# A change to a kernel

A Trainium2 kernel in Tile for eight cores. Each change is traced through the code before it is run; then its result is given, and at the end why.

## The inputs

From the reference program:

~~~python
kernel_name = 'mk_seq_postln_d1_jaxref_r8_cc7ee3'
~~~

The reference program's inputs, by name, type and shape, before any split over the cores:

~~~text
L0_attn_x: bfloat16 [4, 1024, 128]
L0_attn_Wq: bfloat16 [128, 128]
L0_attn_bq: bfloat16 [128]
L0_attn_Wk: bfloat16 [128, 128]
L0_attn_bk: bfloat16 [128]
L0_attn_Wv: bfloat16 [128, 128]
L0_attn_bv: bfloat16 [128]
L0_attn_Wo: bfloat16 [128, 128]
L0_attn_bo: bfloat16 [128]
L0_attn_phase_modulators: bfloat16 [16, 16]
L0_attn_interference_weights: bfloat16 [16]
L0_ffn_router_w: bfloat16 [128, 9]
L0_ffn_router_b: bfloat16 [9]
L0_ffn_w1: bfloat16 [8, 128, 512]
L0_ffn_w2: bfloat16 [8, 512, 128]
~~~

## The kernel

This version passes the check below. Parts that the changes do not touch are left out, as marked.

~~~python
import math
import ml_dtypes
import numpy as np
from concourse import bass, mybir
N_CORES = 8
H, W, D = 16, 16, 8
E_DIM = 128
SEQ, QN = 1024, 512
KT = SEQ // 128
QC = QN // 128
J = 3
NE, F = 8, 512
EPS = 1e-5
LOG2E = 1.0 / math.log(2.0)
T_SCALE = LOG2E / math.sqrt(D) * 256.0
MAGIC = 12582912.0
TWO_PI = 2.0 * math.pi
TWO_PI_HI = 6.28125
PI_HI = 3.140625
KERR = 2.7e-18 * 1000000.0
LIMIT = (100.0 * 256.0 / T_SCALE) ** 2
VS = 32 * H
BF = mybir.dt.bfloat16
# ... lines 24 to 27 left out
ALU = mybir.AluOpType
ACT = mybir.ActivationFunctionType
AX = mybir.AxisListType
NT = 2 * H
AHEAD, SKEW, POOL_END, ACT_END, LATE = 1, 4, 3, 2, 0.5
PA_BUFS, UD_BUFS, UP_BUFS, NZ_BUFS, NM_BUFS = 4, 6, 3, 12, 3
GROUPS = ((0, 8), (8, 16), (16, 24), (24, 28), (28, 30), (30, 31), (31, 32))
def grp(T):
    return next(g for g in GROUPS if g[0] <= T < g[1])
def n_chunks(g):
    return 2 if g[1] - g[0] == 8 else 4
def plan():
    STEP, DT, LAT = 0.265, 0.02, 0.25
# ... lines 41 to 48 left out
    bufs = dict(ACT=PA_BUFS, DVE=UD_BUFS, POOL=UP_BUFS)
    owner, sc_free, rel = {}, [0.0, 0.0], []
    score_n, evac_n, full_prev = 0, 0, False
    norm_q, rb_out, wo_q, wo_cnt = [], [], [], 0
    nz_free, nm_free = NZ_BUFS, NM_BUFS
    pre = dict(PE=[], ACT=[], DVE=[], POOL=[])
    for j in range(J):
        pre["DVE"].append((("vscale", j), 2.3, 4.5 * j, None, False))
    pre["ACT"].append((("touch",), 1.4, 0.0, ("evac", 0, 3), False))
    for k, n in enumerate((9, 10, 11, 0, 1, 2, 3, 4, 5, 6, 7, 8)):
        pre["PE"].append((("proj", n), 0.25, 6.0 + 1.1 * k, None, True))
        pre["ACT"].append((("hi", n), 0.5, 0.0, ("proj", n), False))
        if n < 9:
            pre["DVE"].append((("lo", n), 0.66, 0.0, ("hi", n), False))
        else:
            pre["PE"].append((("nrm", n), 0.15, 0.0, ("hi", n), False))
# ... lines 65 to 67 left out
    nz_done, zc_done, norm_n = 0, 0, 0
    t = 0.0
    def have(key, lat=LAT):
        return key in done and done[key] + lat <= t
    def load(g, dur):
        soon = sum(1.0 if done["tile", k] <= t + dur + 0.3 else LATE for k in queue[g])
        return KT * soon + (KT - cur[g][1] if cur[g] else 0)
    def oldest():
        return min(k[0] for k in chans + lin)
    def pick(on_act, dur):
# ... lines 78 to 87 left out
        T = k[0]
# ... lines 89 to 97 left out
    def release_t16(k):
        h = k[0] // 2
        if not any(c[0] // 2 == h for c in chans + lin):
            done["t16", h] = max(free.values())
    def run(eng, dur, op, key=None):
        ops.append((t, len(ops), op))
        free[eng] = t + dur
        if key:
            done[key] = t + dur
    while wo_cnt < NT:
# ... lines 108 to 110 left out
        for eng in pre:
            if free[eng] <= t and pre[eng]:
                key, dur, t0, dep, sc = pre[eng][0]
                if t >= t0 and (dep is None or have(dep)):
                    ok = [x for x in sc_free if x <= t] if sc else [0]
                    if ok:
# ... lines 117 to 122 left out
                        if eng == "PE":
                            full_prev = True
        if free["ACT"] <= t:
            h, c = divmod(evac_n, 4)
            if nz_done < NT and have(("pv", nz_done)) and nz_free and not any(pre.values()):
                nz_free -= 1
                run("ACT", 0.48, ("nz", nz_done), ("nz", nz_done))
                nz_done += 1
            elif evac_n < 4 * H and have(("score", h, c)):
                run("ACT", 0.905, ("evac", h, c), ("evac", h, c))
# ... lines 133 to 142 left out
        if free["DVE"] <= t:
# ... lines 144 to 147 left out
            elif rb_out and have(("rb", rb_out[0])) and nm_free:
                T = rb_out.pop(0)
# ... lines 150 to 163 left out
        if free["PE"] <= t:
            h, c = divmod(score_n, 4)
            sc_ok = [x for x in sc_free if x <= t]
            op = None
            if score_n < 4 * H and sc_ok and (h < 2 or have(("t16", h - 2))):
                sc_free.remove(sc_ok[0])
                run("PE", 0.64, ("score", h, c), ("score", h, c))
                score_n += 1
                full_prev = True
            elif zc_done < nz_done and have(("nz", zc_done)) and (zc_done not in [g[0] for g in GROUPS] or zc_done == 0
# ... lines 174 to 177 left out
            elif norm_q and sc_ok and have(("recip", grp(norm_q[0])[0])) and (
                    len(rb_out) == 0 and (t - done.get(("norm", norm_q[0] - 1), 0) > 5 or nz_free < 3 or score_n == 4 * H)):
                T = norm_q.pop(0)
# ... lines 181 to 184 left out
            elif wo_q and have(("norm", wo_q[0])):
                T = wo_q.pop(0)
# ... lines 187 to 190 left out
            else:
                mms = []
                for g in range(4):
# ... lines 194 to 199 left out
                    if cur[g]:
                        k, kt = cur[g]
                        T = k[0]
# ... lines 203 to 229 left out
    ident = np.eye(128, dtype=np.float32)
# ... lines 231 to 234 left out
    for par in range(2):
# ... lines 236 to 239 left out
    tab = np.concatenate([sel, blk, seliw.reshape(128, -1)], 1)
# ... lines 241 to 243 left out
def input_shard_spec():
    return {"L0_attn_x": (("core_a", "core_b"), None, None)}
def kernel(tc, ins, outs):
    nc = tc.nc
    scales, shifts, tab_np, masks_np, ident_np = _tables()
    x = ins["L0_attn_x"]
    out = outs[0]
    ident_d = nc.inline_tensor(ident_np.astype(ml_dtypes.bfloat16))
    tab_d = nc.inline_tensor(tab_np)
    mask_d = nc.inline_tensor(masks_np.astype(np.float32))
    identf_d = nc.inline_tensor(ident_np)
    def row(name):
        return ins[name][:].rearrange("(o n) -> o n", o=1)
    half = nc.sync.partition_id() % 2
    with tc.sbuf_pool(name="const", bufs=1) as cp, \
            tc.psum_pool(name="ps", bufs=1) as pp, \
            tc.sbuf_pool(name="scores", bufs=1) as tp16:
        wp_cm = tc.sbuf_pool(name="work", bufs=1)
        wp = wp_cm.__enter__()
        sp_cm = tc.sbuf_pool(name="setup", bufs=1)
        sp = sp_cm.__enter__()
        xk = sp.tile([128, KT, E_DIM], BF, name="xk")
        ident = sp.tile([128, 128], BF, name="ident")
        pmb = sp.tile([128, W * H], BF, name="pmb")
        wraw = sp.tile([128, 3, 128], BF, name="wraw")
        braw = sp.tile([1, 3, 128], BF, name="braw")
        mask = cp.tile([128, 2], F32, name="mask")
        tab = sp.tile([128, tab_np.shape[1]], BF, name="tab")
        identf = cp.tile([128, 128], F32, name="identf")
        iw16 = sp.tile([16, 1], BF, name="iw16")
        bo = cp.tile([1, 128], BF, name="bo")
        xq = cp.tile([128, QC, E_DIM], BF, name="xq")
        rw = cp.tile([128, NE + 1], BF, name="rw")
        rb = cp.tile([1, NE + 1], BF, name="rb")
        nc.sync.dma_start(out=xk[:].rearrange("p (u c) e -> p u (c e)", u=2), in_=x[0].rearrange("(u p c) e -> p u (c e)", u=2, p=128))
        nc.scalar.dma_start(out=pmb[:], in_=ins["L0_attn_phase_modulators"][:, :].rearrange("w h -> (w h)").partition_broadcast(128))
        nc.sync.dma_start(out=ident[:], in_=ident_d[:, :])
        nc.scalar.dma_start(out=wraw[:, 0, :], in_=ins["L0_attn_Wq"][:, :])
        nc.sync.dma_start(out=wraw[:, 1, :], in_=ins["L0_attn_Wk"][:, :])
        nc.sync.dma_start(out=braw[:, 0, :], in_=row("L0_attn_bq"))
        nc.sync.dma_start(out=braw[:, 1, :], in_=row("L0_attn_bk"))
        nc.sync.dma_start(out=mask[:], in_=mask_d[:, :])
        nc.sync.dma_start(out=wraw[:, 2, :], in_=ins["L0_attn_Wv"][:, :])
        nc.sync.dma_start(out=braw[:, 2, :], in_=row("L0_attn_bv"))
        nc.sync.dma_start(out=tab[:], in_=tab_d[:, :])
        nc.sync.dma_start(out=identf[:], in_=identf_d[:, :])
        nc.sync.dma_start(out=iw16[:], in_=ins["L0_attn_interference_weights"][:].rearrange("(n o) -> n o", o=1))
        nc.sync.dma_start(out=bo[:], in_=row("L0_attn_bo"))
        nc.sync.dma_start(out=xq[:], in_=x[0, bass.ds(half * QN, QN), :].rearrange("(p c) e -> p c e", p=128))
        nc.sync.dma_start(out=rw[:], in_=ins["L0_ffn_router_w"][:, :])
        nc.sync.dma_start(out=rb[:], in_=row("L0_ffn_router_b"))
        woe = cp.tile([128, H, 128], BF, name="woe")
        wo_v = ins["L0_attn_Wo"][:, :].rearrange("(h d) e -> d h e", d=D)
        ENGINES = {mybir.EngineType.PE, mybir.EngineType.Activation, mybir.EngineType.DVE, mybir.EngineType.Pool}
        scratch = sp.tile([128, 1], F32, name="scratch")
        sel = cp.tile([128, 248], F32R, name="sel")
        selb = cp.tile([128, 16, 128], F32R, name="selb")
        fill = cp.tile([1, 2, 128], BF, name="fill")
        ones = cp.tile([1, 128], BF, name="ones")
        wpad = sp.tile([128, 2, 16, 4, 8], BF, name="wpad")
        bpad = sp.tile([1, 2, 16, 4, 8], BF, name="bpad")
        vst = cp.tile([128, J * KT * VS + 16], BF, name="vst")
        c2 = sp.tile([128, W * H], F32, name="c2")
        kk = sp.tile([128, W * H], F32, name="kk")
        cexp = cp.tile([128, W * H], F32, name="cexp")
        cdve = cp.tile([128, W * H], F32, name="cdve")
        xkT = sp.tile([128, SEQ], BF, name="xkT")
        bcol = cp.tile([128, 10], F32, name="bcol")
        mbc = cp.tile([128, 8], F32, name="mbc")
        QT = [cp.tile([128, QN], BF, name=f"QT{i}") for i in range(4)]
        KTt = [cp.tile([128, SEQ], BF, name=f"KT{i}") for i in range(4)]
        projs, his, sqs = {}, {}, {}
        half_pe = nc.tensor.partition_id() % 2
        xq_cols = xkT[:, bass.ds(half_pe * QN, QN)]
        def vblk(j, k0, k1, lo, hi):
            return vst[:, 16 + (j * KT + k0) * VS:16 + (j * KT + k1) * VS].rearrange("p (a m) -> p a m", m=32)[:, :, lo:hi]
        def wblk(n, i):
            return wpad[:, n, 4 * i:4 * i + 4].rearrange("p g r d -> p (g r d)")
        def pad_heads(eng, dst, src, n, h0, h1):
            eng.tensor_copy(dst[:, n, h0:h1], src[:, n, D * h0:D * h1].rearrange("p (h d) -> p h d", d=D).unsqueeze(2).to_broadcast([src.shape[0], h1 - h0, 4, D]))
        def emit_proj(n):
            if n < 9:
                i, m, cc = n // 3 + 1, min(n % 3, 1), max(n % 3 - 1, 0)
                w_ = wblk(m, i)
            else:
                i, m, cc = 0, min(n - 9, 1), max(n - 10, 0)
                w_ = wraw[:, m, :]
            projs[n] = pp.tile([128, 512], F32, name="pj", tag="sc", bufs=2)
            nc.tensor.matmul(projs[n][:], lhsT=w_, rhs=xq_cols if m == 0 else xkT[:, 512 * cc:512 * cc + 512], start=True, stop=True)
        def split_hi(ps, m, i):
            hi_t = sp.tile([128, 512], BF, name="hi_t", bufs=2)
            nc.scalar.activation(hi_t[:], ps, ACT.Identity, bias=mbc[:, 4 * m + i:4 * m + i + 1], scale=mask[:, m:m + 1])
            return hi_t
        def split_lo(dst, ps, hi_t, m, i):
            nc.vector.scalar_tensor_tensor(dst, ps, bcol[:, 4 * m + i:4 * m + i + 1], hi_t[:], op0=ALU.add, op1=ALU.add)
        def emit_hi(n):
            if n < 9:
                i, m = n // 3 + 1, min(n % 3, 1)
                his[n] = split_hi(projs[n][:], m, i)
            else:
                m = min(n - 9, 1)
                sqs[n] = sp.tile([128, 512], BF, name="sq", bufs=2)
                nc.scalar.activation(sqs[n][:], projs[n][:], ACT.Square, bias=bcol[:, 8 + m:9 + m])
        def emit_lo(n):
            i, m, cc = n // 3 + 1, min(n % 3, 1), max(n % 3 - 1, 0)
            dst = QT[i][:] if m == 0 else KTt[i][:, 512 * cc:512 * cc + 512]
            split_lo(dst, projs[n][:], his[n], m, i)
        warm = cp.tile([128, 1024], BF, name="warm")
        def keep_busy(n, tag, bufs):
            ps = pp.tile([128, 512], F32, name="warmp", tag=tag, bufs=bufs)
            for _ in range(n):
                nc.tensor.matmul(ps[:], lhsT=warm[:, 0:128], rhs=warm[:, bass.ds(half_pe * QN, QN)], start=True, stop=True)
        with tc.manual_schedule(engines=ENGINES):
# ... lines 357 to 362 left out
            for j in range(J):
                nc.gpsimd.memset(vblk(j, 0, KT, 8, 9), scales[j])
            for n in range(2):
                pad_heads(nc.gpsimd, wpad, wraw, n, 4, 16)
            nc.gpsimd.tensor_copy(selb[:].rearrange("p v (s m) -> p (v s) m", m=16), ident[:].unsqueeze(2).to_broadcast([128, 128, 16]))
            nc.gpsimd.tensor_copy(sel[:], tab[:, 0:248])
            nc.gpsimd.memset(fill[:], 1.0)
            for n in range(2):
                nc.gpsimd.memset(fill[:, n, :].rearrange("p (c r) -> p c r", c=4)[:, :, 0:8 * n + 8], 0.0)
            nc.gpsimd.memset(woe[:], 0.0)
            nc.vector.memset(ones[:], 1.0)
            nc.vector.memset(scratch[:], 0.0)
            nc.scalar.activation(scratch[:], scratch[:], ACT.Sin)
            nc.vector.memset(vst[:, 0:12 * VS].rearrange("p (a m) -> p a m", m=32)[:, :, 0:16], 0.0)
            nc.vector.tensor_scalar(kk[:], pmb[:], 1.0 / math.pi, MAGIC, op0=ALU.mult, op1=ALU.add)
            nc.vector.tensor_scalar(kk[:], kk[:], MAGIC, None, op0=ALU.subtract)
            nc.vector.scalar_tensor_tensor(c2[:], kk[:], -PI_HI, pmb[:], op0=ALU.mult, op1=ALU.add)
            nc.vector.scalar_tensor_tensor(c2[:], kk[:], -(math.pi - PI_HI), c2[:], op0=ALU.mult, op1=ALU.add)
            nc.vector.tensor_scalar(c2[:], c2[:], 3.1415925, -3.1415925, op0=ALU.min, op1=ALU.max)
            for hv in range(2):
                tp = pp.tile([128, 512], BF, name="tp", tag="pv", bufs=2)
                for c in range(4):
                    nc.tensor.transpose(tp[:, 128 * c:128 * c + 128], xk[:, 4 * hv + c, :], ident[:])
                if hv == 1:
                    for n in range(2):
                        pad_heads(nc.vector, bpad, braw, n, 0, 16)
                (nc.scalar.copy if hv == 0 else nc.vector.tensor_copy)(xkT[:, 512 * hv:512 * hv + 512], tp[:])
            bps = pp.tile([128, 10], F32, name="bps", tag="wo", bufs=1)
            for n in range(2):
                for i in range(4):
                    nc.tensor.matmul(bps[:, 4 * n + i:4 * n + i + 1], lhsT=bpad[:, n, 4 * i:4 * i + 4].rearrange("p g r d -> p (g r d)"), rhs=ones[:, 0:1], start=True, stop=True)
                nc.tensor.matmul(bps[:, 8 + n:9 + n], lhsT=braw[:, n, :], rhs=ones[:, 0:1], start=True, stop=True)
            nc.vector.tensor_copy(bcol[:], bps[:])
            for n in range(2):
                nc.vector.tensor_scalar(mbc[:, 4 * n:4 * n + 4], bcol[:, 4 * n:4 * n + 4], mask[:, n:n + 1], None, op0=ALU.mult)
            nc.scalar.activation(c2[:], c2[:], ACT.Sin)
            blocks, vps = [], []
            for m, cc, tag, bufs in ((0, 0, "zc", 1), (1, 0, "pv", 2), (1, 1, "sc", 2)):
                ps = pp.tile([128, 512], F32, name="pj0", tag=tag, bufs=bufs)
                nc.tensor.matmul(ps[:], lhsT=wblk(m, 0), rhs=xkT[:, 512 * cc:512 * cc + 512] if m else xq_cols, start=True, stop=True)
                blocks.append((KTt[0][:, 512 * cc:512 * cc + 512] if m else QT[0][:], ps, split_hi(ps[:], m, 0), m))
            for hv in range(2):
                ps = pp.tile([128, 512], F32, name="pv0", tag="wo" if hv == 0 else "pv", bufs=1 + hv)
                for c in range(4):
                    kt = 4 * hv + c
                    nc.tensor.matmul(ps[:, 128 * c:128 * c + 128], lhsT=xkT[:, 128 * kt:128 * kt + 128], rhs=wraw[:, 2, :], start=True, stop=False)
                    nc.tensor.matmul(ps[:, 128 * c:128 * c + 128], lhsT=ones[:], rhs=braw[:, 2, :], start=False, stop=True)
                vps.append(ps)
            nc.vector.tensor_tensor(c2[:], c2[:], c2[:], op=ALU.mult)
            for dst, ps, hi_t, m in blocks:
                split_lo(dst, ps[:], hi_t, m, 0)
            nc.vector.tensor_scalar(cdve[:], c2[:], -0.5, 0.5, op0=ALU.mult, op1=ALU.add)
            nc.vector.tensor_scalar(cexp[:], c2[:], -math.log(2.0) / 256.0, math.log(2.0) / 256.0, op0=ALU.mult, op1=ALU.add)
        for s in range(8):
            nc.sync.dma_start(out=woe[16 * s:16 * s + 8, :, :], in_=wo_v)
            nc.sync.dma_start(out=woe[16 * s + 9:16 * s + 16, :, :], in_=wo_v[0:7])
        def emit_touch():
            nc.scalar.activation(scratch[:], scratch[:], ACT.Exp)
            keep_busy(12, "zc", 1)
        def emit_vscale(j):
            src = [vps[hv][:].rearrange("p (a d) -> p a d", d=D) for hv in range(2)]
            for hv in range(2):
                nc.vector.tensor_scalar(vblk(j, 4 * hv, 4 * hv + 4, 0, 8), src[hv], scales[j], None, op0=ALU.mult)
            for hv in range(2):
                nc.vector.scalar_tensor_tensor(vblk(j, 4 * hv, 4 * hv + 4, 9, 16), src[hv][:, :, 0:7], scales[j],
                                               vblk(j, 4 * hv, 4 * hv + 4, 0, 7), op0=ALU.mult, op1=ALU.subtract)
        iwc = cp.tile([128, 2], F32, name="iwc")
        flag = cp.tile([1, 1], I32, name="flag")
        chk = {}
        def emit_nrm(n):
            if n == 9:
                chk["np"] = pp.tile([128, KT + QC, H], F32, name="nps", tag="zc", bufs=1)
            for c in range(4):
                nc.tensor.matmul(chk["np"][:, 4 * (n - 9) + c, :], lhsT=sqs[n][:, 128 * c:128 * c + 128], rhs=tab[:, 248:264], start=True, stop=True)
        def emit_chk(k):
            if k == 0:
                chk["nm"] = sp.tile([128, 2, H], F32, name="nm")
                for n, (a, b) in enumerate(((0, QC), (QC, QC + KT))):
                    nc.vector.tensor_reduce(chk["nm"][:, n, :], chk["np"][:, a:b, :].rearrange("p c h -> p h c"), axis=AX.X, op=ALU.max)
            elif k == 1:
                chk["nmp"] = pp.tile([16, 2, 128], F32, name="nmp", tag="zc", bufs=1)
                for n in range(2):
                    nc.tensor.transpose(chk["nmp"][:, n, :], chk["nm"][:, n, :], identf[:])
            elif k == 2:
                nmx = sp.tile([16, 2], F32, name="nmx")
                chk["pr"] = sp.tile([16, 1], F32, name="nprod")
                nc.vector.tensor_reduce(nmx[:], chk["nmp"][:], axis=AX.X, op=ALU.max)
                nc.vector.tensor_tensor(chk["pr"][:], nmx[:, 0:1], nmx[:, 1:2], op=ALU.mult)
            elif k == 3:
                npt = pp.tile([128, 18], F32, name="npt", tag="zc", bufs=1)
                chk["pt"], chk["iw"] = npt[0:1, 0:16], npt[:, 16:18]
                nc.tensor.transpose(chk["pt"], chk["pr"][:], identf[0:16, 0:16])
                for par in range(2):
                    nc.tensor.matmul(chk["iw"][:, par:par + 1], lhsT=tab[0:16, 264 + 128 * par:392 + 128 * par], rhs=iw16[:], start=True, stop=True)
            else:
                nmax = sp.tile([1, 1], F32, name="nmax")
                nc.vector.tensor_reduce(nmax[:], chk["pt"], axis=AX.X, op=ALU.max)
                nc.vector.tensor_scalar(flag[:], nmax[:], LIMIT, None, op0=ALU.is_le)
                nc.vector.tensor_scalar(flag[:], flag[:], -1.0, 1.0, op0=ALU.mult, op1=ALU.add)
                nc.vector.tensor_copy(iwc[:], chk["iw"])
        t16s, scs, tiles, pvs, nzs, zcs, rs, rbps, nms = {}, {}, {}, {}, {}, {}, {}, {}, {}
        pools = {}
        def col_of(T, g, i):
            w, h = 4 * (2 * (T % 2) + i) + g, T // 2
            return slice(w * H + h, w * H + h + 1)
        def emit_score(h, c):
            i, g = h // 4, h % 4
            if c == 0:
                t16s[h] = tp16.tile([128, SEQ * QN // 128], I16, name="t16", bufs=2)
            ps = scs[h, c] = pp.tile([128, 1024], F32, name="sc", tag="sc", bufs=2)
            for b in range(2):
                kt = 2 * c + b
                nc.tensor.matmul(ps[:, 512 * b:512 * b + 512], lhsT=KTt[i][32 * g:32 * g + 24, 128 * kt:128 * kt + 128],
                                 rhs=QT[i][32 * g:32 * g + 24, :], start=True, stop=True)
        def emit_evac(h, c):
            nc.scalar.activation(t16s[h][:, 1024 * c:1024 * c + 1024], scs[h, c][:], ACT.Copy, scale=T_SCALE)
        def emit_act_exp(key):
            T, g, i, j = key
            tiles[key] = pt = wp.tile([128, SEQ * QN // 128], BF, name="pa", bufs=PA_BUFS)
            nc.scalar.activation(pt[:], t16s[T // 2][:], ACT.Exp, scale=cexp[:, col_of(T, g, i)])
        def emit_lin_exp(key, on_pool):
            T, g, i, j = key
            if on_pool:
                ut = wp.tile([128, SEQ * QN // 128], I16, name="up", bufs=UP_BUFS)
            else:
                ut = wp.tile([128, SEQ * QN // 128], I16, name="ud", bufs=UD_BUFS)
            tiles[key] = ut.bitcast(BF)
            (nc.gpsimd if on_pool else nc.vector).tensor_scalar(
                ut[:], t16s[T // 2][:], cdve[:, col_of(T, g, i)], 16256.0 + 128.0 * shifts[j], op0=ALU.mult, op1=ALU.add)
        def emit_pv(mms):
            for (T, g, i, j), kt, first, last in mms:
                if T not in pvs:
                    pvs[T] = pp.tile([128, QN], F32, name="pv", tag="pv", bufs=2)
                base = (j * KT + kt) * VS + 32 * (T // 2) + (16 if i == 0 else 0)
                nc.tensor.matmul(pvs[T][32 * g:32 * g + 32, :], lhsT=vst[:, base:base + 32],
                                 rhs=tiles[T, g, i, j][:, 512 * kt:512 * kt + 512], start=first, stop=last)
        def emit_nz(T):
            if T == 0:
                sp_cm.__exit__(None, None, None)
                pools["cm"] = tc.sbuf_pool(name="norm", bufs=1, reuse_waits="tile")
                pools["nz"] = pools["cm"].__enter__()
            nzs[T] = pools["nz"].tile([128, QN], F32R, name="nz", bufs=NZ_BUFS)
            nc.scalar.copy(nzs[T][:], pvs[T][:])
        def emit_zc(T):
            a, b = grp(T)
            n, nch = b - a, n_chunks((a, b))
            cw, rows = QN // nch, 128 // nch
            if T == a:
                zcs[a] = pp.tile([128, cw], F32, name="zc", tag="zc", bufs=1)
                if 8 * n < rows:
                    nc.tensor.matmul(zcs[a][:], lhsT=fill[:, n - 1, :], rhs=ones[:], start=True, stop=False)
            for c in range(nch):
                off = rows * c + 8 * (T - a)
                nc.tensor.matmul(zcs[a][:], lhsT=sel[:, 120 - off:248 - off], rhs=nzs[T][:, cw * c:cw * c + cw],
                                 start=(T == a and c == 0 and 8 * n == rows), stop=(T == b - 1 and c == nch - 1))
        def emit_recip(a):
            if a == GROUPS[-1][0]:
                keep_busy(4, "pv", 2)
            cw = QN // n_chunks(grp(a))
            rs[a] = pools["nz"].tile([128, cw], F32R, name="r", bufs=2)
            with nc.allow_low_precision(reason="float32r holds what the matmul reads"):
                nc.vector.reciprocal(rs[a][:], zcs[a][:])
        def emit_rb(T):
            a, b = grp(T)
            nch = n_chunks((a, b))
            cw, rows = QN // nch, 128 // nch
            rbps[T] = pp.tile([128, QN], F32, name="rbp", tag="sc", bufs=2)
            for c in range(nch):
                nc.tensor.matmul(rbps[T][:, cw * c:cw * c + cw], lhsT=selb[:, rows * c // 8 + T - a, :], rhs=rs[a][:], start=True, stop=True)
        def emit_norm(T):
            if T == NT - 1:
                keep_busy(3, "pv", 2)
            nms[T] = pools["nz"].tile([128, QN], BF, name="nm", bufs=NM_BUFS)
            nc.vector.scalar_tensor_tensor(nms[T][:], nzs[T][:].bitcast(F32), iwc[:, T % 2:T % 2 + 1], rbps[T][:], op0=ALU.mult, op1=ALU.mult)
        def emit_wo(T, last):
            if "wo" not in pools:
                pools["wo"] = pp.tile([128, QC, E_DIM], F32, name="wo", tag="wo", bufs=1)
                for c in range(QC):
                    nc.tensor.matmul(pools["wo"][:, c, :], lhsT=ones[:], rhs=bo[:], start=(c == 0), stop=False)
            wo = pools["wo"]
            for c in range(QC):
                nc.tensor.matmul(wo[:, c, :], lhsT=nms[T][:, 128 * c:128 * c + 128], rhs=woe[:, T // 2, :],
                                 start=False, stop=last and c == QC - 1)
        emitters = dict(score=emit_score, evac=emit_evac, aexp=emit_act_exp, lexp=emit_lin_exp, pv=emit_pv, nz=emit_nz,
                        zc=emit_zc, recip=emit_recip, rb=emit_rb, norm=emit_norm, wo=emit_wo,
                        touch=emit_touch, vscale=emit_vscale, proj=emit_proj, hi=emit_hi, lo=emit_lo, nrm=emit_nrm, chk=emit_chk)
        res = cp.tile([128, QC, E_DIM], F32, name="res")
# ... lines 550 to 552 left out
        w1 = tp16.tile([128, NE, F], BF, name="w1", tag="t16", bufs=2)
        w2 = tp16.tile([128, NE, 4, E_DIM], BF, name="w2", tag="t16", bufs=2)
        nc.sync.dma_start(out=w1[:], in_=ins["L0_ffn_w1"][:, :, :].rearrange("e d f -> d e f"))
        nc.sync.dma_start(out=w2[:], in_=ins["L0_ffn_w2"][:, :, :].rearrange("e (c p) d -> p e c d", p=128))
        for c in range(QC):
            nc.vector.tensor_tensor(res[:, c, :], xq[:, c, :], pools["wo"][:, c, :], op=ALU.add)
        pools["cm"].__exit__(None, None, None)
        wp_cm.__exit__(None, None, None)
        unsafe = nc.values_load(flag[:], min_val=0, max_val=1, skip_runtime_bounds_check_because="the flag is the result of a comparison")
        with tc.If(unsafe, preferred_fallthrough_block=False):
            with tc.sbuf_pool(name="redo", bufs=1) as fp:
                att = fp.tile([128, H, QC, D], F32, name="att")
                iwr = fp.tile([128, W], BF, name="iwr")
                iwf = fp.tile([128, W], F32, name="iwf")
                wof = fp.tile([128, E_DIM], BF, name="wof")
                bof = fp.tile([128, E_DIM], BF, name="bof")
# ... lines 569 to 578 left out
                with tc.For_i(0, H * QC, 1) as n:
                    qh = fp.tile([24, 128], BF, name="qh")
                    kh = fp.tile([24, SEQ], BF, name="kh")
                    nc.sync.dma_start(out=qh[:], in_=qd[bass.ds(n * 32, 24), :])
                    nc.sync.dma_start(out=kh[:], in_=kd[bass.ds((n // QC) * 32, 24), :])
                    acc = fp.tile([128, SEQ], F32, name="facc")
                    s0 = fp.tile([128, SEQ], F32, name="fs0")
                    sps = pp.tile([128, 1024], F32, name="fsc", tag="sc", bufs=2)
# ... lines 587 to 590 left out
                    with tc.For_i(0, W, 1) as w:
                        s_ = fp.tile([128, SEQ], F32, name="fs")
                        z_ = fp.tile([128, SEQ], F32, name="fz")
                        n_ = fp.tile([128, SEQ], F32, name="fn")
                        cw = fp.tile([128, 1], F32, name="fcw")
                        nmx_ = fp.tile([128, 1], F32, name="fm")
                        sm_ = fp.tile([128, 1], F32, name="fsum")
# ... lines 598 to 615 left out
                    op_ = pp.tile([128, D], F32, name="fo", tag="zc", bufs=1)
                    pt_ = fp.tile([128, SEQ], BF, name="fp")
                    for hv in range(2):
                        tps = pp.tile([128, 512], F32, name="ft", tag="pv", bufs=2)
# ... lines 620 to 626 left out
                tps = pp.tile([128, 512], F32, name="ft2", tag="pv", bufs=2)
                fat = fp.tile([128, 512], BF, name="fat")
                attc = fp.tile([128, QC, E_DIM], F32, name="attc")
# ... lines 630 to 633 left out
                rps = pp.tile([128, QC, E_DIM], F32, name="fr", tag="zc", bufs=1)
# ... lines 635 to 638 left out
        with tc.sbuf_pool(name="tail", bufs=1, reuse_waits="tile") as wp:
            st = wp.tile([128, 2, QC, 6], F32, name="st")
            mv = wp.tile([128, 2, QC, 2], F32, name="mv")
            std = wp.tile([128, 2, QC], F32, name="std")
            rstd = wp.tile([128, 2, QC], F32, name="rstd")
            mhalf = wp.tile([128, QC], F32, name="mhalf")
            epst = wp.tile([128, 1], F32, name="epst")
            dummy = wp.tile([1, 1], F32, name="dummy")
            x1 = wp.tile([128, QC, E_DIM], F32, name="x1")
            x1T = wp.tile([128, QN], BF, name="x1T")
            x1L = wp.tile([128, QN], BF, name="x1L")
            pr = wp.tile([128, QC, NE + 1], F32, name="pr")
            den = wp.tile([128, QC, NE + 1], F32, name="den")
            sm = wp.tile([128, QC], F32, name="sm")
            top = wp.tile([128, QC, 8], F32, name="top")
            lgs = wp.tile([128, QC, NE + 1], F32, name="lgs")
            rest = wp.tile([128, QC, NE + 1], F32, name="rest")
            gate = wp.tile([128, QC, NE + 1], F32, name="gate")
            gx = wp.tile([128, QC], F32, name="gx")
            acc = wp.tile([128, QC, E_DIM], F32, name="acc")
            mine = wp.tile([128, 2, 2 * E_DIM], BF, name="mine")
            every = wp.tile([128, 2, N_CORES, 2 * E_DIM], BF, name="every")
            hps, hts, yps = {}, {}, {}
            def layernorm(n, dst, src, c0, c1, on_pool=False):
                for c in range(c0, c1):
                    nc.vector.bn_stats(st[:, n, c, :], src[:, c, :])
# ... lines 665 to 672 left out
                for c in range(c0, c1):
                    nc.vector.tensor_scalar(dst(c), src[:, c, :], mv[:, n, c, 0:1], rstd[:, n, c:c + 1], op0=ALU.subtract, op1=ALU.mult)
            def touch(func):
                nc.scalar.activation(dummy[:], dummy[:], func)
            def transposes(v):
                tps = pp.tile([128, 256], F32, name="tpf", tag="pv", bufs=2)
                for c in range(2):
                    nc.tensor.transpose(tps[:, 128 * c:128 * c + 128], x1[:, 2 * v + c, :], identf[:])
                nc.scalar.copy(x1T[:, 256 * v:256 * v + 256], tps[:])
                nc.vector.tensor_tensor(x1L[:, 256 * v:256 * v + 256], tps[:], x1T[:, 256 * v:256 * v + 256], op=ALU.subtract)
            def ffn_up(v, e):
                hps[v, e] = pp.tile([128, 1024], F32, name="hp", tag="sc", bufs=2)
                for f in range(4):
                    nc.tensor.matmul(hps[v, e][:, 256 * f:256 * f + 256], lhsT=w1[:, e, 128 * f:128 * f + 128], rhs=x1T[:, 256 * v:256 * v + 256], start=True, stop=True)
            def ffn_gelu(v, e):
                hts[v, e] = wp.tile([128, 4, 256], BF, name="hT", bufs=4)
                nc.scalar.activation(hts[v, e][:].rearrange("p f n -> p (f n)"), hps[v, e][:], ACT.Gelu)
            def ffn_down(v, e):
                yps[v, e] = pp.tile([128, 2, E_DIM], F32, name="yp", tag=("pv", "pv", "wo")[e % 3], bufs=(2, 2, 1)[e % 3])
                for c in range(2):
                    for f in range(4):
                        nc.tensor.matmul(yps[v, e][:, c, :], lhsT=hts[v, e][:, f, 128 * c:128 * c + 128], rhs=w2[:, e, f, :], start=(f == 0), stop=(f == 3))
            def ffn_acc(v, e):
                for c in range(2 * v, 2 * v + 2):
                    nc.vector.scalar_tensor_tensor(acc[:, c, :], yps[v, e][:, c - 2 * v, :], gate[:, c, e:e + 1], acc[:, c, :], op0=ALU.mult, op1=ALU.add)
            def wide(t):
                return t.unsqueeze(2).to_broadcast([128, QC, NE + 1])
            with tc.manual_schedule(engines={mybir.EngineType.PE, mybir.EngineType.Activation, mybir.EngineType.DVE}):
# ... lines 701 to 704 left out
                lg = pp.tile([128, QC, NE + 1], F32, name="lg", tag="zc", bufs=1)
# ... lines 706 to 759 left out
~~~

## The check

Each version is built for the chip and then run in the instruction-level simulator with its race detector on. The run must end, and the outputs must be finite and agree with the reference within bounds. A version can fail by a data race, a semaphore race, a deadlock, NaN or inf, wrong values, a read of memory that it has not written, or a refusal by the build. The simulator fills memory that was never written with NaN and refuses most reads of bytes that still belong to an earlier tile. Tile gives a tile its slot at its first write; tiles of one tag take their slots in the order in which the code first writes them, while other ready work may be reordered; a deadlock over slots is found when the kernel is built. The race detector takes semaphore waits and drains, with what follows from them, as order. Queue order serves between TensorE's matmuls and transposes, except in the row-tile case below; on another engine it does not order a compute instruction's write after an earlier compute instruction's read, whatever the distance. It also counts as data races, when nothing orders them, two engines on one PSUM bank and 32-partition quadrant, reads included; two matmuls from different row tiles of one tiling mode into one bank and quadrant; and two Pool instructions in which different Q7 cores both read or both write the same 16 partitions, the cores being counted from each operand's start partition. A wait on an engine's compute instruction covers its earlier compute instructions. Most reads of SBUF or PSUM bytes last written under another tensor's name are refused, padding included.

## Change 1, to the kernel above

~~~diff
--- before.py
+++ after.py
@@ -54,9 +54,8 @@
     pre = dict(PE=[], ACT=[], DVE=[], POOL=[])
     for j in range(J):
         pre["DVE"].append((("vscale", j), 2.3, 4.5 * j, None, False))
-    pre["ACT"].append((("touch",), 1.4, 0.0, ("evac", 0, 3), False))
     for k, n in enumerate((9, 10, 11, 0, 1, 2, 3, 4, 5, 6, 7, 8)):
-        pre["PE"].append((("proj", n), 0.25, 6.0 + 1.1 * k, None, True))
+        pre["PE"].append((("proj", n), 0.25, 11.6 + 2.6 * k, None, True))
         pre["ACT"].append((("hi", n), 0.5, 0.0, ("proj", n), False))
         if n < 9:
             pre["DVE"].append((("lo", n), 0.66, 0.0, ("hi", n), False))
@@ -124,7 +123,7 @@
                             full_prev = True
         if free["ACT"] <= t:
             h, c = divmod(evac_n, 4)
-            if nz_done < NT and have(("pv", nz_done)) and nz_free and not any(pre.values()):
+            if nz_done < NT and have(("pv", nz_done)) and nz_free:
                 nz_free -= 1
                 run("ACT", 0.48, ("nz", nz_done), ("nz", nz_done))
                 nz_done += 1
@@ -165,7 +164,7 @@
             h, c = divmod(score_n, 4)
             sc_ok = [x for x in sc_free if x <= t]
             op = None
-            if score_n < 4 * H and sc_ok and (h < 2 or have(("t16", h - 2))):
+            if score_n < 4 * H and sc_ok and (h < 2 or have(("t16", h - 2))) and (h < 4 or have(("lo", 3 * (h // 4) - 1))):
                 sc_free.remove(sc_ok[0])
                 run("PE", 0.64, ("score", h, c), ("score", h, c))
                 score_n += 1
@@ -260,24 +259,37 @@
             tc.sbuf_pool(name="scores", bufs=1) as tp16:
         wp_cm = tc.sbuf_pool(name="work", bufs=1)
         wp = wp_cm.__enter__()
-        sp_cm = tc.sbuf_pool(name="setup", bufs=1)
-        sp = sp_cm.__enter__()
-        xk = sp.tile([128, KT, E_DIM], BF, name="xk")
-        ident = sp.tile([128, 128], BF, name="ident")
-        pmb = sp.tile([128, W * H], BF, name="pmb")
-        wraw = sp.tile([128, 3, 128], BF, name="wraw")
-        braw = sp.tile([1, 3, 128], BF, name="braw")
+        nz_cm = tc.sbuf_pool(name="norm", bufs=1)
+        nzp = nz_cm.__enter__()
+        def slot(name):
+            return nzp.tile([128, 1024], BF, name=name, tag="nz", bufs=NZ_BUFS)
+        xk = slot("xk")[:].rearrange("p (c e) -> p c e", c=KT)
+        bpad = slot("bpad")[0:1, :].rearrange("p (n h r d) -> p n h r d", n=2, h=H, r=4)
+        raw = slot("raw")
+        braw = raw[0:1, 0:384].rearrange("p (n e) -> p n e", n=3)
+        iw16 = raw[0:16, 384:385]
+        pmb = raw[:, 512:768]
+        ident = raw[:, 768:896]
+        coef = slot("coef")
+        kk, c2 = coef[:, 0:512].bitcast(F32), coef[:, 512:1024].bitcast(F32)
+        xkT = slot("xkT")
+        wpad = slot("wpad")[:].rearrange("p (n h r d) -> p n h r d", n=2, h=H, r=4)
+        hi_ts = slot("hi_t")
+        sq_ts = slot("sq")
+        misc = slot("misc")
+        tab = misc[:, 0:520]
+        wraw = misc[:, 520:904].rearrange("p (n e) -> p n e", n=3)
+        scratch = misc[:, 904:906].bitcast(F32)
+        norms = slot("norms")[:].bitcast(F32)
         mask = cp.tile([128, 2], F32, name="mask")
-        tab = sp.tile([128, tab_np.shape[1]], BF, name="tab")
         identf = cp.tile([128, 128], F32, name="identf")
-        iw16 = sp.tile([16, 1], BF, name="iw16")
         bo = cp.tile([1, 128], BF, name="bo")
         xq = cp.tile([128, QC, E_DIM], BF, name="xq")
         rw = cp.tile([128, NE + 1], BF, name="rw")
         rb = cp.tile([1, NE + 1], BF, name="rb")
-        nc.sync.dma_start(out=xk[:].rearrange("p (u c) e -> p u (c e)", u=2), in_=x[0].rearrange("(u p c) e -> p u (c e)", u=2, p=128))
-        nc.scalar.dma_start(out=pmb[:], in_=ins["L0_attn_phase_modulators"][:, :].rearrange("w h -> (w h)").partition_broadcast(128))
-        nc.sync.dma_start(out=ident[:], in_=ident_d[:, :])
+        nc.sync.dma_start(out=xk.rearrange("p (u c) e -> p u (c e)", u=2), in_=x[0].rearrange("(u p c) e -> p u (c e)", u=2, p=128))
+        nc.scalar.dma_start(out=pmb, in_=ins["L0_attn_phase_modulators"][:, :].rearrange("w h -> (w h)").partition_broadcast(128))
+        nc.sync.dma_start(out=ident, in_=ident_d[:, :])
         nc.scalar.dma_start(out=wraw[:, 0, :], in_=ins["L0_attn_Wq"][:, :])
         nc.sync.dma_start(out=wraw[:, 1, :], in_=ins["L0_attn_Wk"][:, :])
         nc.sync.dma_start(out=braw[:, 0, :], in_=row("L0_attn_bq"))
@@ -285,9 +297,9 @@
         nc.sync.dma_start(out=mask[:], in_=mask_d[:, :])
         nc.sync.dma_start(out=wraw[:, 2, :], in_=ins["L0_attn_Wv"][:, :])
         nc.sync.dma_start(out=braw[:, 2, :], in_=row("L0_attn_bv"))
-        nc.sync.dma_start(out=tab[:], in_=tab_d[:, :])
+        nc.sync.dma_start(out=tab, in_=tab_d[:, :])
         nc.sync.dma_start(out=identf[:], in_=identf_d[:, :])
-        nc.sync.dma_start(out=iw16[:], in_=ins["L0_attn_interference_weights"][:].rearrange("(n o) -> n o", o=1))
+        nc.sync.dma_start(out=iw16, in_=ins["L0_attn_interference_weights"][:].rearrange("(n o) -> n o", o=1))
         nc.sync.dma_start(out=bo[:], in_=row("L0_attn_bo"))
         nc.sync.dma_start(out=xq[:], in_=x[0, bass.ds(half * QN, QN), :].rearrange("(p c) e -> p c e", p=128))
         nc.sync.dma_start(out=rw[:], in_=ins["L0_ffn_router_w"][:, :])
@@ -295,19 +307,14 @@
         woe = cp.tile([128, H, 128], BF, name="woe")
         wo_v = ins["L0_attn_Wo"][:, :].rearrange("(h d) e -> d h e", d=D)
         ENGINES = {mybir.EngineType.PE, mybir.EngineType.Activation, mybir.EngineType.DVE, mybir.EngineType.Pool}
-        scratch = sp.tile([128, 1], F32, name="scratch")
         sel = cp.tile([128, 248], F32R, name="sel")
         selb = cp.tile([128, 16, 128], F32R, name="selb")
         fill = cp.tile([1, 2, 128], BF, name="fill")
         ones = cp.tile([1, 128], BF, name="ones")
-        wpad = sp.tile([128, 2, 16, 4, 8], BF, name="wpad")
-        bpad = sp.tile([1, 2, 16, 4, 8], BF, name="bpad")
         vst = cp.tile([128, J * KT * VS + 16], BF, name="vst")
-        c2 = sp.tile([128, W * H], F32, name="c2")
-        kk = sp.tile([128, W * H], F32, name="kk")
         cexp = cp.tile([128, W * H], F32, name="cexp")
         cdve = cp.tile([128, W * H], F32, name="cdve")
-        xkT = sp.tile([128, SEQ], BF, name="xkT")
+        hi_n = [0]
         bcol = cp.tile([128, 10], F32, name="bcol")
         mbc = cp.tile([128, 8], F32, name="mbc")
         QT = [cp.tile([128, QN], BF, name=f"QT{i}") for i in range(4)]
@@ -331,19 +338,20 @@
             projs[n] = pp.tile([128, 512], F32, name="pj", tag="sc", bufs=2)
             nc.tensor.matmul(projs[n][:], lhsT=w_, rhs=xq_cols if m == 0 else xkT[:, 512 * cc:512 * cc + 512], start=True, stop=True)
         def split_hi(ps, m, i):
-            hi_t = sp.tile([128, 512], BF, name="hi_t", bufs=2)
-            nc.scalar.activation(hi_t[:], ps, ACT.Identity, bias=mbc[:, 4 * m + i:4 * m + i + 1], scale=mask[:, m:m + 1])
+            hi_t = (hi_ts if hi_n[0] != 2 else sq_ts)[:, 512 * (hi_n[0] % 2):512 * (hi_n[0] % 2) + 512]
+            hi_n[0] += 1
+            nc.scalar.activation(hi_t, ps, ACT.Identity, bias=mbc[:, 4 * m + i:4 * m + i + 1], scale=mask[:, m:m + 1])
             return hi_t
         def split_lo(dst, ps, hi_t, m, i):
-            nc.vector.scalar_tensor_tensor(dst, ps, bcol[:, 4 * m + i:4 * m + i + 1], hi_t[:], op0=ALU.add, op1=ALU.add)
+            nc.vector.scalar_tensor_tensor(dst, ps, bcol[:, 4 * m + i:4 * m + i + 1], hi_t, op0=ALU.add, op1=ALU.add)
         def emit_hi(n):
             if n < 9:
                 i, m = n // 3 + 1, min(n % 3, 1)
                 his[n] = split_hi(projs[n][:], m, i)
             else:
                 m = min(n - 9, 1)
-                sqs[n] = sp.tile([128, 512], BF, name="sq", bufs=2)
-                nc.scalar.activation(sqs[n][:], projs[n][:], ACT.Square, bias=bcol[:, 8 + m:9 + m])
+                sqs[n] = sq_ts[:, 512 * (n % 2):512 * (n % 2) + 512]
+                nc.scalar.activation(sqs[n], projs[n][:], ACT.Square, bias=bcol[:, 8 + m:9 + m])
         def emit_lo(n):
             i, m, cc = n // 3 + 1, min(n % 3, 1), max(n % 3 - 1, 0)
             dst = QT[i][:] if m == 0 else KTt[i][:, 512 * cc:512 * cc + 512]
@@ -364,25 +372,25 @@
                 nc.gpsimd.memset(vblk(j, 0, KT, 8, 9), scales[j])
             for n in range(2):
                 pad_heads(nc.gpsimd, wpad, wraw, n, 4, 16)
-            nc.gpsimd.tensor_copy(selb[:].rearrange("p v (s m) -> p (v s) m", m=16), ident[:].unsqueeze(2).to_broadcast([128, 128, 16]))
+            nc.gpsimd.tensor_copy(selb[:].rearrange("p v (s m) -> p (v s) m", m=16), ident.unsqueeze(2).to_broadcast([128, 128, 16]))
             nc.gpsimd.tensor_copy(sel[:], tab[:, 0:248])
             nc.gpsimd.memset(fill[:], 1.0)
             for n in range(2):
                 nc.gpsimd.memset(fill[:, n, :].rearrange("p (c r) -> p c r", c=4)[:, :, 0:8 * n + 8], 0.0)
             nc.gpsimd.memset(woe[:], 0.0)
             nc.vector.memset(ones[:], 1.0)
-            nc.vector.memset(scratch[:], 0.0)
-            nc.scalar.activation(scratch[:], scratch[:], ACT.Sin)
+            nc.vector.memset(scratch, 0.0)
+            nc.scalar.activation(scratch, scratch, ACT.Sin)
             nc.vector.memset(vst[:, 0:12 * VS].rearrange("p (a m) -> p a m", m=32)[:, :, 0:16], 0.0)
-            nc.vector.tensor_scalar(kk[:], pmb[:], 1.0 / math.pi, MAGIC, op0=ALU.mult, op1=ALU.add)
-            nc.vector.tensor_scalar(kk[:], kk[:], MAGIC, None, op0=ALU.subtract)
-            nc.vector.scalar_tensor_tensor(c2[:], kk[:], -PI_HI, pmb[:], op0=ALU.mult, op1=ALU.add)
-            nc.vector.scalar_tensor_tensor(c2[:], kk[:], -(math.pi - PI_HI), c2[:], op0=ALU.mult, op1=ALU.add)
-            nc.vector.tensor_scalar(c2[:], c2[:], 3.1415925, -3.1415925, op0=ALU.min, op1=ALU.max)
+            nc.vector.tensor_scalar(kk, pmb, 1.0 / math.pi, MAGIC, op0=ALU.mult, op1=ALU.add)
+            nc.vector.tensor_scalar(kk, kk, MAGIC, None, op0=ALU.subtract)
+            nc.vector.scalar_tensor_tensor(c2, kk, -PI_HI, pmb, op0=ALU.mult, op1=ALU.add)
+            nc.vector.scalar_tensor_tensor(c2, kk, -(math.pi - PI_HI), c2, op0=ALU.mult, op1=ALU.add)
+            nc.vector.tensor_scalar(c2, c2, 3.1415925, -3.1415925, op0=ALU.min, op1=ALU.max)
             for hv in range(2):
                 tp = pp.tile([128, 512], BF, name="tp", tag="pv", bufs=2)
                 for c in range(4):
-                    nc.tensor.transpose(tp[:, 128 * c:128 * c + 128], xk[:, 4 * hv + c, :], ident[:])
+                    nc.tensor.transpose(tp[:, 128 * c:128 * c + 128], xk[:, 4 * hv + c, :], ident)
                 if hv == 1:
                     for n in range(2):
                         pad_heads(nc.vector, bpad, braw, n, 0, 16)
@@ -395,7 +403,7 @@
             nc.vector.tensor_copy(bcol[:], bps[:])
             for n in range(2):
                 nc.vector.tensor_scalar(mbc[:, 4 * n:4 * n + 4], bcol[:, 4 * n:4 * n + 4], mask[:, n:n + 1], None, op0=ALU.mult)
-            nc.scalar.activation(c2[:], c2[:], ACT.Sin)
+            nc.scalar.activation(c2, c2, ACT.Sin)
             blocks, vps = [], []
             for m, cc, tag, bufs in ((0, 0, "zc", 1), (1, 0, "pv", 2), (1, 1, "sc", 2)):
                 ps = pp.tile([128, 512], F32, name="pj0", tag=tag, bufs=bufs)
@@ -408,17 +416,14 @@
                     nc.tensor.matmul(ps[:, 128 * c:128 * c + 128], lhsT=xkT[:, 128 * kt:128 * kt + 128], rhs=wraw[:, 2, :], start=True, stop=False)
                     nc.tensor.matmul(ps[:, 128 * c:128 * c + 128], lhsT=ones[:], rhs=braw[:, 2, :], start=False, stop=True)
                 vps.append(ps)
-            nc.vector.tensor_tensor(c2[:], c2[:], c2[:], op=ALU.mult)
+            nc.vector.tensor_tensor(c2, c2, c2, op=ALU.mult)
             for dst, ps, hi_t, m in blocks:
                 split_lo(dst, ps[:], hi_t, m, 0)
-            nc.vector.tensor_scalar(cdve[:], c2[:], -0.5, 0.5, op0=ALU.mult, op1=ALU.add)
-            nc.vector.tensor_scalar(cexp[:], c2[:], -math.log(2.0) / 256.0, math.log(2.0) / 256.0, op0=ALU.mult, op1=ALU.add)
+            nc.vector.tensor_scalar(cdve[:], c2, -0.5, 0.5, op0=ALU.mult, op1=ALU.add)
+            nc.vector.tensor_scalar(cexp[:], c2, -math.log(2.0) / 256.0, math.log(2.0) / 256.0, op0=ALU.mult, op1=ALU.add)
         for s in range(8):
             nc.sync.dma_start(out=woe[16 * s:16 * s + 8, :, :], in_=wo_v)
             nc.sync.dma_start(out=woe[16 * s + 9:16 * s + 16, :, :], in_=wo_v[0:7])
-        def emit_touch():
-            nc.scalar.activation(scratch[:], scratch[:], ACT.Exp)
-            keep_busy(12, "zc", 1)
         def emit_vscale(j):
             src = [vps[hv][:].rearrange("p (a d) -> p a d", d=D) for hv in range(2)]
             for hv in range(2):
@@ -431,33 +436,33 @@
         chk = {}
         def emit_nrm(n):
             if n == 9:
-                chk["np"] = pp.tile([128, KT + QC, H], F32, name="nps", tag="zc", bufs=1)
+                chk["np"] = pp.tile([128, KT + QC, H], F32, name="nps", tag="wo", bufs=1)
             for c in range(4):
                 nc.tensor.matmul(chk["np"][:, 4 * (n - 9) + c, :], lhsT=sqs[n][:, 128 * c:128 * c + 128], rhs=tab[:, 248:264], start=True, stop=True)
         def emit_chk(k):
             if k == 0:
-                chk["nm"] = sp.tile([128, 2, H], F32, name="nm")
+                chk["nm"] = norms[:, 0:32].rearrange("p (n h) -> p n h", n=2)
                 for n, (a, b) in enumerate(((0, QC), (QC, QC + KT))):
                     nc.vector.tensor_reduce(chk["nm"][:, n, :], chk["np"][:, a:b, :].rearrange("p c h -> p h c"), axis=AX.X, op=ALU.max)
             elif k == 1:
-                chk["nmp"] = pp.tile([16, 2, 128], F32, name="nmp", tag="zc", bufs=1)
+                chk["nmp"] = pp.tile([16, 2, 128], F32, name="nmp", tag="wo", bufs=1)
                 for n in range(2):
                     nc.tensor.transpose(chk["nmp"][:, n, :], chk["nm"][:, n, :], identf[:])
             elif k == 2:
-                nmx = sp.tile([16, 2], F32, name="nmx")
-                chk["pr"] = sp.tile([16, 1], F32, name="nprod")
-                nc.vector.tensor_reduce(nmx[:], chk["nmp"][:], axis=AX.X, op=ALU.max)
-                nc.vector.tensor_tensor(chk["pr"][:], nmx[:, 0:1], nmx[:, 1:2], op=ALU.mult)
+                nmx = norms[0:16, 32:34]
+                chk["pr"] = norms[0:16, 34:35]
+                nc.vector.tensor_reduce(nmx, chk["nmp"][:], axis=AX.X, op=ALU.max)
+                nc.vector.tensor_tensor(chk["pr"], nmx[:, 0:1], nmx[:, 1:2], op=ALU.mult)
             elif k == 3:
-                npt = pp.tile([128, 18], F32, name="npt", tag="zc", bufs=1)
+                npt = pp.tile([128, 18], F32, name="npt", tag="wo", bufs=1)
                 chk["pt"], chk["iw"] = npt[0:1, 0:16], npt[:, 16:18]
-                nc.tensor.transpose(chk["pt"], chk["pr"][:], identf[0:16, 0:16])
+                nc.tensor.transpose(chk["pt"], chk["pr"], identf[0:16, 0:16])
                 for par in range(2):
-                    nc.tensor.matmul(chk["iw"][:, par:par + 1], lhsT=tab[0:16, 264 + 128 * par:392 + 128 * par], rhs=iw16[:], start=True, stop=True)
+                    nc.tensor.matmul(chk["iw"][:, par:par + 1], lhsT=tab[0:16, 264 + 128 * par:392 + 128 * par], rhs=iw16, start=True, stop=True)
             else:
-                nmax = sp.tile([1, 1], F32, name="nmax")
-                nc.vector.tensor_reduce(nmax[:], chk["pt"], axis=AX.X, op=ALU.max)
-                nc.vector.tensor_scalar(flag[:], nmax[:], LIMIT, None, op0=ALU.is_le)
+                nmax = norms[0:1, 35:36]
+                nc.vector.tensor_reduce(nmax, chk["pt"], axis=AX.X, op=ALU.max)
+                nc.vector.tensor_scalar(flag[:], nmax, LIMIT, None, op0=ALU.is_le)
                 nc.vector.tensor_scalar(flag[:], flag[:], -1.0, 1.0, op0=ALU.mult, op1=ALU.add)
                 nc.vector.tensor_copy(iwc[:], chk["iw"])
         t16s, scs, tiles, pvs, nzs, zcs, rs, rbps, nms = {}, {}, {}, {}, {}, {}, {}, {}, {}
@@ -467,6 +472,8 @@
             return slice(w * H + h, w * H + h + 1)
         def emit_score(h, c):
             i, g = h // 4, h % 4
+            if (h, c) == (1, 0):
+                keep_busy(8, "zc", 1)
             if c == 0:
                 t16s[h] = tp16.tile([128, SEQ * QN // 128], I16, name="t16", bufs=2)
             ps = scs[h, c] = pp.tile([128, 1024], F32, name="sc", tag="sc", bufs=2)
@@ -497,11 +504,7 @@
                 nc.tensor.matmul(pvs[T][32 * g:32 * g + 32, :], lhsT=vst[:, base:base + 32],
                                  rhs=tiles[T, g, i, j][:, 512 * kt:512 * kt + 512], start=first, stop=last)
         def emit_nz(T):
-            if T == 0:
-                sp_cm.__exit__(None, None, None)
-                pools["cm"] = tc.sbuf_pool(name="norm", bufs=1, reuse_waits="tile")
-                pools["nz"] = pools["cm"].__enter__()
-            nzs[T] = pools["nz"].tile([128, QN], F32R, name="nz", bufs=NZ_BUFS)
+            nzs[T] = nzp.tile([128, QN], F32R, name="nz", bufs=NZ_BUFS)
             nc.scalar.copy(nzs[T][:], pvs[T][:])
         def emit_zc(T):
             a, b = grp(T)
@@ -519,7 +522,7 @@
             if a == GROUPS[-1][0]:
                 keep_busy(4, "pv", 2)
             cw = QN // n_chunks(grp(a))
-            rs[a] = pools["nz"].tile([128, cw], F32R, name="r", bufs=2)
+            rs[a] = nzp.tile([128, cw], F32R, name="r", bufs=2)
             with nc.allow_low_precision(reason="float32r holds what the matmul reads"):
                 nc.vector.reciprocal(rs[a][:], zcs[a][:])
         def emit_rb(T):
@@ -532,7 +535,7 @@
         def emit_norm(T):
             if T == NT - 1:
                 keep_busy(3, "pv", 2)
-            nms[T] = pools["nz"].tile([128, QN], BF, name="nm", bufs=NM_BUFS)
+            nms[T] = nzp.tile([128, QN], BF, name="nm", bufs=NM_BUFS)
             nc.vector.scalar_tensor_tensor(nms[T][:], nzs[T][:].bitcast(F32), iwc[:, T % 2:T % 2 + 1], rbps[T][:], op0=ALU.mult, op1=ALU.mult)
         def emit_wo(T, last):
             if "wo" not in pools:
@@ -545,7 +548,7 @@
                                  start=False, stop=last and c == QC - 1)
         emitters = dict(score=emit_score, evac=emit_evac, aexp=emit_act_exp, lexp=emit_lin_exp, pv=emit_pv, nz=emit_nz,
                         zc=emit_zc, recip=emit_recip, rb=emit_rb, norm=emit_norm, wo=emit_wo,
-                        touch=emit_touch, vscale=emit_vscale, proj=emit_proj, hi=emit_hi, lo=emit_lo, nrm=emit_nrm, chk=emit_chk)
+                        vscale=emit_vscale, proj=emit_proj, hi=emit_hi, lo=emit_lo, nrm=emit_nrm, chk=emit_chk)
         res = cp.tile([128, QC, E_DIM], F32, name="res")
         with tc.manual_schedule(engines=ENGINES):
             for op in plan():
@@ -556,7 +559,7 @@
         nc.sync.dma_start(out=w2[:], in_=ins["L0_ffn_w2"][:, :, :].rearrange("e (c p) d -> p e c d", p=128))
         for c in range(QC):
             nc.vector.tensor_tensor(res[:, c, :], xq[:, c, :], pools["wo"][:, c, :], op=ALU.add)
-        pools["cm"].__exit__(None, None, None)
+        nz_cm.__exit__(None, None, None)
         wp_cm.__exit__(None, None, None)
         unsafe = nc.values_load(flag[:], min_val=0, max_val=1, skip_runtime_bounds_check_because="the flag is the result of a comparison")
         with tc.If(unsafe, preferred_fallthrough_block=False):
~~~

### Trace

1. Hunks in order.
 - `plan`: `touch` is removed; the proj start becomes `11.6 + 2.6 * k`; `not any(pre.values())` leaves the nz condition; scores with h >= 4 gain `have(("lo", 3 * (h // 4) - 1))`.
 - Pools: `sp` is gone. `nzp` opens at the start, and ten `slot(...)` tiles of 2048 bytes use tag "nz" (NZ_BUFS = 12). The setup names become views of them.
 - `split_hi`/`emit_hi`: hand-rotated halves of `hi_ts` and `sq_ts`.
 - Setup body: `[:]` is dropped on names that are now APs.
 - `emit_touch` is removed with its `keep_busy(12, "zc", 1)`; `keep_busy(8, "zc", 1)` is added in `emit_score` at (1, 0).
 - `emit_nrm`/`emit_chk`: PSUM tag "zc" becomes "wo"; `norms` views replace small tiles.
 - `emit_nz`, `emit_recip`, `emit_norm` and the pool exit use `nzp`/`nz_cm`; `reuse_waits="tile"` goes from the norm pool.

2. View layouts.
 - misc: tab 0:520. Its uses reach `392+128*par` = 520 for par = 1, and its parts are 248 + 16 + 256 = 520. wraw is 520:904 (384 = 3*128). scratch is 904:906, two bf16 making one fp32 at byte 1808, a multiple of 4.
 - raw: braw 0:384, iw16 at 384, pmb 512:768 (256 = W*H), ident 768:896. All are disjoint.
 - coef: 512 bf16 = 256 fp32 each for kk and c2.
 - wpad and bpad: 2*16*4*8 = 1024. xkT: 1024 = SEQ. xk: 8*128 = 1024.
 - norms: 512 fp32, with columns 0:32, 32:34, 34 and 35 in use.
 Nothing overlaps and no view leaves its tile.

3. Who writes each view before its first read?
 - xk, pmb, ident, wraw, braw, tab and iw16 come by DMA, all placed above the manual block.
 - scratch comes from `nc.vector.memset(scratch, 0.0)` before the Sin.
 - kk is written from pmb, then c2 from kk.
 - bpad is filled by `pad_heads(nc.vector, bpad, braw, n, 0, 16)` before the bps matmuls.
 - wpad heads 4 to 16 are written by Pool; heads 0 to 4 are presumably in left-out lines 357 to 362, which the diff does not touch.
 - norms 0:32 is written at chk 0, 32:34 and 34 at chk 2, 35 at chk 4, each ahead of its reader.
 Each read is under the slot's own name, so the padding rule is not met.

4. Does the hand rotation overwrite live halves? The setup calls use hi_n = 0: hi_ts lower; 1: hi_ts upper; 2: sq_ts lower. All three are read by `split_lo` in the same block. `sqs[9]` = upper, `sqs[10]` = lower, `sqs[11]` = upper. Overwriting sqs[9] is sound only if nrm(9) is emitted before hi(11). The loop appends proj 9, nrm 9, proj 10, nrm 10, proj 11 to `pre["PE"]`, and hi(11) depends on proj 11. Program order is right, and the write-after-read is an overlap that Tile tracks and waits on.

5. For hi_ts in the plan: hi_n starts at 3 with proj 0, alternating halves. hi(n+2) must be emitted after lo(n). proj spacing is 2.6, so hi(n+2) follows hi(n) by about 5. lo(n) heads the DVE list once the vscales (last t0 = 9.0) are done, and it starts as soon as DVE falls free, one tile later. Also, each proj holds one of two sc slots until it is evacuated. The bookkeeping lines 117 to 122 are left out, but the time margin in the printed lines suffices.

6. Tag "nz" holds 12 slots with 10 setup tiles, while the plan believes `nz_free` = 12. Can an nz wait on a slot whose last reader comes later on ACT's own queue?
 - Early releases: xk after the transposes, bpad after bps, coef after cexp, sq after nrm(11).
 - Late: xkT, wpad and hi_t until proj 8/lo 8, at 11.6 + 2.6*11 = 40.2 plus about 2; raw and misc until chk 3, whose position is in lines 65 to 67, left out. Taking the worst case, chk comes after lo 8, near t = 44.
 - Slots for nz until then: 12 - 5 late - 1 for norms = 6.
 - nz(T) needs 8 channels (4 g, 2 i), each one tile on ACT or three tiles (3 j) on DVE and Pool. A tile has 4096 elements per partition: about 1.1 us on DVE at best by the Trainium skill's VectorE rates (four elements a cycle at 0.96 GHz), over 3.4 us on ACT, and no less on Pool. Together that is under 1.6 per us. By t = 44 at most about 70 tiles exist, of which ACT makes at most 13, so at most about 32 channels, or 4 T.
 Up to four nz fit into 6 slots. After chk 4 every setup slot is free, and group (0, 8), which keeps eight nz alive until recip, finds 12. Rotating in ring order instead would give nz 2 the slot of xk, equally free. No cycle forms.

7. Does `name="nz"` share the tag of `tag="nz"`? The passing code pairs `name="t16", bufs=2` with w1's `tag="t16"` in tp16 as the same two slots. If they did not share, 20 to 24 KiB more would be needed; the sum cannot be formed with certainty. With sharing, the norm pool is 12*2048 + 2*1024 + 3*1024 = 29696 bytes, the same as before. The old setup pool, roughly 18 KiB, overlaid it. The peak therefore does not grow.

8. PSUM "wo" (one bank): bps, pv0 (hv 0), nps, nmp, npt, wo. nps needs `vps[0]` released, which means after vscale 2. vscale 2 has t0 = 9.0 and heads the DVE list, so it is emitted near 10. nrm(9) follows proj at 11.6 plus hi 0.5 plus latencies, above 12.5. vscale precedes it in the code, so neither order nor slot closes a loop. npt is read by the `iwc` copy at chk 4, and `emit_wo` needs a norm, which needs eight T, well after. The order holds.

9. PSUM "zc": pj0 (m = 0), warmp at score (1, 0), then zcs[0]. pj0 is released after its `split_lo`, inside the first block. warmp has no reader; PE alone writes it. zcs[0] starts with `sel` over K = 128 (n = 8, 8*8 = 64 = rows), so both use the full array and queue order serves. Moving chk off "zc" means an early zc group cannot interleave with nps.

10. Removing `not any(pre.values())` lets nz and zc come before the projections end. Its former purpose was the `sp_cm.__exit__` in emit_nz, which is gone. nz reads pvs and writes its own slot; nothing else depended on the gate.

11. The score gate: h = 4 needs lo 2 (proj 0, 1, 2 give i = 1 since `i = n // 3 + 1`); h = 8 needs lo 5; h = 12 needs lo 8. lo runs in list order on DVE, so QT[i] and both KTt halves are written before the emitted score reads them. With the later projections this gate is right.

12. Removed touch: its Exp only warmed the table, and no output reads scratch afterwards. The emitters dict drops the key together with the plan entry.

13. Operand legality. chk 3 has lhsT `tab[0:16, ...]` and rhs iw16 both at partition 0. `chk["pr"]` is fp32 with identf[0:16, 0:16]. DVE operands all start at partition 0, so no two quadrants mix. bf16-to-fp32 bitcast on an AP changes the element count; the code bitcasts tiles and same-size APs elsewhere, and the offsets are even.

14. Pool exit: nz_cm, entered after wp_cm, leaves first; the order is nested. "tail" keeps its reuse waits, and the redo pool is unchanged. Left-out redo lines could name setup tiles, but those were closed in the old version too.

15. Weighing. No fault was found. The riskiest new access is nz taking slots still owned by setup views; it is closed by `11.6 + 2.6 * k` ending the projections before a fifth T, with six slots on hand. The residue is the unseen chk placement and the size-changing bitcast. The forecast is that the version passes.

Verdict before the run: it passes the check (chance of passing: 79 in 100).

### Result

The version passed the check.

## Why change 1 passed

A near version deadlocked:

~~~text
concourse.bass_interp.DeadlockException: Deadlock detected!
Tile nmp_673 (needed by I-674, InstMatmult from kernel.py::450) is waiting for a slot of tag 'zc' of pool 'ps' (bufs=1); all of that tag's slots are held by zc_660.
Tile up_735 (needed by I-736, InstTensorScalarPtr from kernel.py::497) is waiting for a slot of tag 'up' (without tag= or offset=, a tile's tag is its name) of pool 'work' (bufs=3); all of that tag's slots are held by up_586, up_634, up_682.
If the tiles on a line above must be live at the same time, raise bufs= for their tag or give some of them another tag.
[cut]
~~~

From that version to this one:

~~~diff
--- before.py
+++ after.py
@@ -56,5 +56,5 @@
         pre["DVE"].append((("vscale", j), 2.3, 4.5 * j, None, False))
     for k, n in enumerate((9, 10, 11, 0, 1, 2, 3, 4, 5, 6, 7, 8)):
-        pre["PE"].append((("proj", n), 0.25, 6.0 + 3.0 * k, None, True))
+        pre["PE"].append((("proj", n), 0.25, 11.6 + 2.6 * k, None, True))
         pre["ACT"].append((("hi", n), 0.5, 0.0, ("proj", n), False))
         if n < 9:
@@ -339,5 +339,5 @@
             nc.tensor.matmul(projs[n][:], lhsT=w_, rhs=xq_cols if m == 0 else xkT[:, 512 * cc:512 * cc + 512], start=True, stop=True)
         def split_hi(ps, m, i):
-            hi_t = hi_ts[:, 512 * (hi_n[0] % 2):512 * (hi_n[0] % 2) + 512]
+            hi_t = (hi_ts if hi_n[0] != 2 else sq_ts)[:, 512 * (hi_n[0] % 2):512 * (hi_n[0] % 2) + 512]
             hi_n[0] += 1
             nc.scalar.activation(hi_t, ps, ACT.Identity, bias=mbc[:, 4 * m + i:4 * m + i + 1], scale=mask[:, m:m + 1])
@@ -437,5 +437,5 @@
         def emit_nrm(n):
             if n == 9:
-                chk["np"] = pp.tile([128, KT + QC, H], F32, name="nps", tag="zc", bufs=1)
+                chk["np"] = pp.tile([128, KT + QC, H], F32, name="nps", tag="wo", bufs=1)
             for c in range(4):
                 nc.tensor.matmul(chk["np"][:, 4 * (n - 9) + c, :], lhsT=sqs[n][:, 128 * c:128 * c + 128], rhs=tab[:, 248:264], start=True, stop=True)
@@ -446,5 +446,5 @@
                     nc.vector.tensor_reduce(chk["nm"][:, n, :], chk["np"][:, a:b, :].rearrange("p c h -> p h c"), axis=AX.X, op=ALU.max)
             elif k == 1:
-                chk["nmp"] = pp.tile([16, 2, 128], F32, name="nmp", tag="zc", bufs=1)
+                chk["nmp"] = pp.tile([16, 2, 128], F32, name="nmp", tag="wo", bufs=1)
                 for n in range(2):
                     nc.tensor.transpose(chk["nmp"][:, n, :], chk["nm"][:, n, :], identf[:])
@@ -455,5 +455,5 @@
                 nc.vector.tensor_tensor(chk["pr"], nmx[:, 0:1], nmx[:, 1:2], op=ALU.mult)
             elif k == 3:
-                npt = pp.tile([128, 18], F32, name="npt", tag="zc", bufs=1)
+                npt = pp.tile([128, 18], F32, name="npt", tag="wo", bufs=1)
                 chk["pt"], chk["iw"] = npt[0:1, 0:16], npt[:, 16:18]
                 nc.tensor.transpose(chk["pt"], chk["pr"], identf[0:16, 0:16])
~~~

The place most easily broken is the PSUM tag of the check tiles. Change 1 drops `not any(pre.values())` from the nz condition, so a copy, and behind it `zcs[0]`, can be emitted while setup operations are pending. `zcs[a]` takes the single "zc" slot at `T == a` and keeps it until `emit_recip` has read it, which needs all eight T of group (0, 8).

The near version left `nps`, `nmp` and `npt` on "zc". Its message says `nmp_673` waits for a slot held by `zc_660`. Likely the `nmp` transposes stood on the PE queue ahead of the pv and zc matmuls that would finish that group. The `up` tiles then stayed unread, which would explain the second line, `up_735` behind three held `up` slots.

This version writes `tag="wo", bufs=1` for all three. On "wo" the next tile is the one in `emit_wo`, after a norm and so after the first group's recip. The setup's `pv0` there is released by `vscale` 2, due at 9.0, before nrm 9 can follow a proj at 11.6. The deciding rule, one live tile per slot of a tag, is in the message. In the earlier kernel the dropped condition kept `zcs[0]` behind the check. The build found the cycle, so no program reached a chip.

The trace in hindsight. The forecast was right. Steps 8 and 9 decided it: step 8 walks the "wo" tiles in order, and step 9 says moving chk off "zc" stops interleaving, though it names `nps` where the message names `nmp`, and it does not follow the cycle.

Step 10 is false in "nothing else depended on the gate": in the earlier kernel the condition also kept `zcs[0]` behind `nps`, `nmp` and `npt` on the one "zc" slot.

The message's "a tile's tag is its name" settles step 7: `name="nz"` shares `tag="nz"`. The pass settles the size-changing bitcast of step 13 for the build and simulator. Steps 5 and 6 rested on left-out lines for the bookkeeping and the chk placement. Step 15 ranked the nz slots as riskiest and omitted the "zc" tag.

To carry over. When a scheduling condition is dropped so that a long accumulation group may start earlier, list every tile sharing that group's PSUM tag with bufs=1 and check that none is first written, on the queue that must finish the group, while the group holds the slot.
